# A change to a kernel

A Trainium2 kernel in raw Bass. Each change is traced through the code before it is run; then its result is given, and at the end why.

## The inputs

From the reference program:

~~~python
kernel_name = 'mk_adj_preln_d4_adj_256_8db07b'
~~~

The reference program's inputs, by name, type and shape:

~~~text
x: float32 [128, 64, 256]
adj: float32 [64, 64]
L0_gnn_Wg0: float32 [256, 256]
L0_gnn_bg0: float32 [256]
L0_gnn_Wg1: float32 [256, 256]
L0_gnn_bg1: float32 [256]
L0_gnn_Wih: float32 [4, 1024, 256]
L0_gnn_Whh: float32 [4, 1024, 256]
L0_gnn_bih: float32 [4, 1024]
L0_gnn_bhh: float32 [4, 1024]
L1_gnn_W_lin: float32 [256, 256]
L1_gnn_W_val: float32 [256, 256]
L1_gnn_a: float32 [4, 64]
L1_gnn_W_out: float32 [256, 256]
L1_gnn_src: int32 [512]
L1_gnn_dst: int32 [512]
L2_gnn_W1: float32 [512, 256]
L2_gnn_b1: float32 [512]
L2_gnn_g1: float32 [512]
L2_gnn_be1: float32 [512]
L2_gnn_W2: float32 [256, 512]
L2_gnn_b2: float32 [256]
L2_gnn_g2: float32 [256]
L2_gnn_be2: float32 [256]
L3_gnn_W: float32 [256, 256]
L3_gnn_a: float32 [512, 1]
~~~

## The kernel

This version passes the check below. Parts that the changes do not touch are left out, as marked.

~~~python
from contextlib import ExitStack
import concourse.bass as bass
from concourse import mybir
F32 = mybir.dt.float32
F32R = mybir.dt.float32r
I32 = mybir.dt.int32
ALU = mybir.AluOpType
ACT = mybir.ActivationFunctionType
AX = mybir.AxisListType
P = 128
BATCH, NODES, D = 128, 64, 256
ROWS = BATCH * NODES
KD = D // P
TILE_GRAPHS = P // NODES
GT = 4
GROWS = GT * P
NG = ROWS // GROWS
EDGES = 512
EC = EDGES // P
HEADS, DH = 4, 64
SKIPS = 4
SPILLS = 4
HID2 = 512
KH = HID2 // P
EPS = 1e-5
LOG_EPS = 1e-8
SLOTS = 32
# ... lines 28 to 37 left out
def f32(ap):
    return ap.bitcast(F32)
# ... lines 40 to 49 left out
    def sb(name, shape, dt=F32):
        at = -(-nc.sbuf_base // 32) * 32
        gap = -at % LINE // 4
        if gap:
            ctx.enter_context(nc.sbuf_tensor(name + "_gap", [P, gap], F32))
        return ctx.enter_context(nc.sbuf_tensor(name, shape, dt))
# ... lines 56 to 67 left out
class Placed:
    def __init__(self, nc, at, unit=LINE):
        self.nc, self.at, self.unit = nc, at, unit
    def __call__(self, name, shape, dt=F32):
        t = self.nc.alloc_sbuf_tensor_at(name, shape, dt, offset=self.at)
        words = 1
        for n in shape[1:]:
            words *= n
# ... lines 76 to 82 stand in the diff
        self.a = a
        sb = Placed(nc, self.ROWS_AT)
        self.x = [sb(f"l_x{b}", [P, GT, D]) for b in range(2)]
        self.w = [sb(f"l_w{b}", [P, KD, GROWS]) for b in range(2)]
        sb = Placed(nc, self.CONSTS_AT)
        self.hat = sb("l_hat", [P, NODES])
        cols = sb("l_cols", [P, 3 * KH + 3 * KD])
        self.cols, at = {}, 0
        for n, w in (("b1", KH), ("g1", KH), ("be1", KH), ("b2", KD), ("g2", KD), ("be2", KD)):
            self.cols[n] = cols[:, at:at + w]
            at += w
        sb = Placed(nc, self.RANK_AT)
        self.own, self.other = sb("l_own", [P, GROWS]), sb("l_other", [P, GROWS])
        sb = Placed(nc, self.ROWS_AT)
# ... lines 97 to 99 left out
        self.ident, self.ident_r = sb("l_ident", [P, P]), sb("l_ident_r", [P, P], F32R)
# ... lines 101 to 103 left out
        sb = Placed(nc, self.OPEN_AT)
# ... lines 105 to 109 left out
        self.opened = {n: core.sem("d_" + n) for n in "stats var_eps rstd_ready normed h_done hat_ready w1_hi_ready w1_ready".split()}
# ... lines 111 to 119 left out
        sb = Placed(core.nc, at)
# ... lines 121 to 124 left out
        self.tab, place = {}, {}
# ... lines 126 to 129 left out
        self.late = late
        sb = Placed(core.nc, place["both"])
# ... lines 132 to 136 left out
        sb = Placed(core.nc, at + self.BYTES, 32)
# ... lines 138 to 148 left out
        sb = Placed(core.nc, at + self.BYTES + 4 * NODES * NODES, 32)
# ... lines 150 to 157 left out
        self.landed, self.step = core.sem("t_landed"), core.sem("t_step")
        self.deg_ready, self.root_ready = core.sem("t_deg_ready"), core.sem("t_root_ready")
        self.products, self.rows, self.made = core.sem("t_products"), core.sem("t_rows"), core.sem("t_made")
# ... lines 161 to 174 left out
    def __init__(self, eng, sem, n=0):
        self.eng, self.sem, self.n = eng, sem, n
# ... lines 177 to 180 left out
def gcn_phase(core, x, w, bg, adj_t, HT, wih, lstm_first):
# ... lines 182 to 185 left out
    with ExitStack() as ctx:
        sb, ps = allocator(nc, ctx)
# ... lines 188 to 225 left out
        def half(it, s, b):
# ... lines 227 to 229 left out
        with nc.Block() as block:
# ... lines 231 to 263 left out
            def _(dve):
# ... lines 265 to 299 left out
                def weights():
# ... lines 301 to 320 left out
                def body(it):
                    more = not (isinstance(it, int) and it == NI - 1)
                    for s in range(1, STAGES - 1):
                        for b in range(NB):
# ... lines 325 to 330 left out
                            if not more and s == 2:
                                cols = slice(b * D, (b + 1) * D)
# ... lines 333 to 420 left out
        sb = Placed(core.nc, Late.ROWS_AT)
        self.hi, self.lo = (sb(f"b_xs{n}0", [P, KD, GROWS], F32R) for n in ("hi", "lo"))
        self.end = sb.at
# ... lines 424 to 427 left out
def lstm_phase(core, wih, whh, bih, bhh, HT, first, spill, spilled, x, tables, late):
    nc = core.nc
    NC4 = 4 * D
    I, F, G, O = range(4)
    SIG = {I: ACT.Sigmoid, F: ACT.Sigmoid, G: ACT.Tanh, O: ACT.Sigmoid}
    with ExitStack() as ctx:
        sb, ps = allocator(nc, ctx)
        raw = [first[0], sb("b_raw1", [P, KD, NC4])]
        w_hi, w_lo = ([None, [first[i], sb(f"b_w{n}11", [P, KD, NC4], F32R)]] for i, n in ((1, "hi"), (2, "lo")))
# ... lines 437 to 440 left out
        rows = first[3]
# ... lines 442 to 455 left out
        class Plan:
# ... lines 457 to 485 left out
            def windows(self, it, b, k, t):
                rows = HT[:, k, self.first * NODES:self.end * NODES]
# ... lines 488 to 506 left out
        with nc.Block() as block:
            @block.sync
            def _(sp):
# ... lines 510 to 516 left out
                rows = ROWS // SPILLS
# ... lines 518 to 535 left out
            def _(pe):
                for plan in plans:
                    slot = plan.p % 2
                    wait(pe, w_ready, w_count[plan.p - 1])
                    def body(it, plan=plan, slot=slot):
                        for t in range(plan.p):
                            for b in range(2):
                                for s in range(2):
# ... lines 544 to 553 left out
                                    for g in plan.order(t):
                                        c = slice(g * D + s * P, g * D + s * P + P)
                                        out = pG[s][:, g, 0:plan.n]
                                        pairs = [(0, xs_hi[b], xs_lo[b], k) for k in range(KD)]
# ... lines 558 to 606 left out
            def _(dve):
# ... lines 608 to 625 left out
                V, tab = nc.vector, tables.tab
# ... lines 627 to 651 left out
                    link(V.tensor_tensor(tables.eye2[:, :], tab["ident"][:, 0:NODES], tab["ident"][:, NODES:], ALU.add))
# ... lines 653 to 675 left out
                            last = V.tensor_copy(tab["sign"][r, k, col:col + 1], tables.sgn[r, k:k + 1])
                    link(last)
                def halves(hi, lo, full):
# ... lines 679 to 713 left out
                for plan, after in zip(plans, plans[1:] + [None]):
                    n, T = plan.n, plan.p
                    weights_later = T < SKIPS and plan.first == 0
                    def body(it, end=False, plan=plan, after=after, n=n, T=T, weights_later=weights_later):
                        for t in range(T):
                            for b in range(2):
# ... lines 720 to 760 left out
                                if weights_later and t == T - 1 and b == 0:
                                    wc = NC4 // plan.its
                                    cols = bass.ds(it * wc, wc)
# ... lines 764 to 779 left out
def edge_attention(core, x, x2, tables, h_rows, spilled, pairs, late):
    nc = core.nc
    NQ, QG, QT = 4, 32, 16
    GG = GT * TILE_GRAPHS
    NJ = QT // GT
    AHEAD = 2
    HG = GG // 2
    NH = QG // HG
# ... lines 788 to 815 stand in the diff
        NZ = 3
# ... lines 817 to 839 stand in the diff
            b = (KD * (GG * (m - 1) + i) + k) % NZ
            return pZ[b // KD][:, b % KD, :]
        def bank(m, t):
            if t % 2 == 0:
                return pU
            return pZ[1][:, 1, :] if m else pE
        def halves_of(G, h):
            return x2[G][:, HG // TILE_GRAPHS * (h % KD):HG // TILE_GRAPHS * (h % KD + 1), :]
        with nc.Block() as block:
            @block.sync
            def _(sp):
# ... lines 851 to 856 left out
                def keep(G, m):
# ... lines 858 to 865 left out
                def body(q, last=False):
                    if not last:
                        load(NJ * q + 4, 4)
                    keep(NJ * q + 3, 3)
                    if not last:
                        for m in range(4, 7):
                            load(NJ * q + m + 1, m + 1)
# ... lines 873 to 878 stand in the diff
                            sp.wait_ge(x1_out[b], 16 * NG // 2)
                            sp.dma_start(late.x[b][:, :, :], x2[b]).then_inc(late.x_in[b], 16)
                        for t, n in zip(late.w, ("w1", "w2")):
                            sp.dma_start(t[:, :, :].rearrange("p k c -> p (k c)"),
                                         late.a[n].rearrange("p k c -> p (k c)")).then_inc(late.w_in, 16)
                    for h in range(NH):
                        sp.wait_ge(sem["x2_done"], NH * q + h + 1)
# ... lines 886 to 888 left out
                    if not last:
                        w, lw = AHEAD * GT, (AHEAD + 1) * GG
                        ahead, now = (lin[:, n * P:(n + 1) * P].rearrange("p (s c) -> p s c", c=SLOTS)[:, :, 0:lw] for n in (1, 0))
                        sp.dma_start(now, ahead).then_inc(sem["moved"], 16)
                        sp.dma_start(vals[:, 0:w, :], vals[:, QT:QT + w, :]).then_inc(sem["moved"], 16)
# ... lines 894 to 905 left out
            def _(pool):
# ... lines 907 to 909 left out
                def root(q, m):
                    G = NJ * q + m
                    pool.wait_ge(sem["var_eps"], G + 1)
                    wait(pool, sem["normed"], G)
                    nc.gpsimd.tensor_tensor(rstd[:, :], ve[:, :], mhalf[:, :], ALU.pow).then_inc(sem["rstd_ready"], 1)
                def make_pairs(first, end):
# ... lines 916 to 922 stand in the diff
                def body(q, last=False):
                    for m in range(3, NJ if last else NJ + 3):
                        root(q, m)
                        if isinstance(q, int) and q == 0 and m in (3, 4):
# ... lines 927 to 933 left out
                pool.wait_ge(tables.made, ONE_HOT)
# ... lines 935 to 943 left out
            def _(pe):
                def turn_back(q, m):
# ... lines 946 to 948 left out
                    else:
                        wait(pe, sem["lin_done"], NJ * q + m)
                    if m == 3:
                        wait(pe, sem["x2_done"], NH * q - 1)
# ... lines 953 to 965 left out
                def linear(q, m):
                    G = NJ * q + m
# ... lines 968 to 974 left out
                def turn_linear(q, m):
                    pe.wait_ge(sem["lin_row"], NJ * q + m + 1)
                    for t in range(GT):
                        c = slice(t * P, (t + 1) * P)
                        last = nc.tensor.transpose(lin_bank(m, 1)[:, c], lin_row[:, c], tab["ident"][:, :])
                    last.then_inc(sem["lin_t"], 1)
                def project(q, m, t):
                    if m == 2 and t == 0:
                        wait(pe, sem["x2_done"], NH * q)
                    wait(pe, sem["s_lo"], QT * q + GT * m + t - 1)
                    c = slice(t * P, (t + 1) * P)
                    for k in range(KD):
                        last = mm3(nc, bank(m, t), hT_hi[m % 2][:, k, c], hT_lo[m % 2][:, k, c],
                                   tab["wqv_hi"][:, k, :], tab["wqv_lo"][:, k, :], k == 0, k == KD - 1)
                    last.then_inc(sem["u_mm"], 1)
                def gather(q, m, i):
                    gi = QG * q + GG * m + i
                    pe.wait_ge(sem["s_lo"], QT * q + GT * m + i // 2 + 1)
                    for k in range(KD):
# ... lines 994 to 1000 stand in the diff
                    if pair == 0 and m:
                        pe.wait_ge(sem["soft"], SOFT * q + 1)
                    at = SLOTS - 2 - 2 * pair
                    for k in range(KD):
# ... lines 1005 to 1061 stand in the diff
                    pe.wait_ge(sem["y_hi"], n + 1)
                    pe.wait_ge(sem["y_lo"], n + 1)
                    if h >= 2:
                        pe.wait_ge(sem["x2_done"], n - 1)
                    for t in range(GT // 2):
                        for k in range(KD):
                            c = slice((GT // 2 * k + t) * P, (GT // 2 * k + t + 1) * P)
                            last = mm3(nc, pO[b][:, t * D:(t + 1) * D], yT_hi[b][:, c], yT_lo[b][:, c],
                                       tab["wo_hi"][:, k, :], tab["wo_lo"][:, k, :], k == 0, k == KD - 1)
                    last.then_inc(sem["o_mm"], 1)
                def group(q, m, end=2 * NJ):
                    n = m + 2
                    for i in range(GG):
                        gather(q, m, i)
# ... lines 1076 to 1084 stand in the diff
                            score(q, m, i // 2 - 1)
                        elif i == 0 and m > 1:
                            score(q, m - 1, GG // 2 - 1)
                            if m == NJ:
                                add_linear(q)
                        if n < end:
                            if i == 0:
# ... lines 1092 to 1114 stand in the diff
                            sums(q, h + 1)
                        project_out(q, h)
                def sort_rows():
                    for i in range(2):
                        for c in range(EC):
                            last = nc.tensor.matmul(pZ[0][:, i, :], tables.spread[:, i, c, :], tables.perm[:, c, :],
                                                    start=c == 0, stop=c == EC - 1)
                    last.then_inc(tables.products, 1)
                def scale_row():
                    nc.tensor.matmul(pE[:, 0:NODES], tables.ones[:, :], tables.scaled[0:NODES, :], start=True, stop=True)\
                        .then_inc(tables.products, 1)
                def turn_rows():
                    pe.wait_ge(tables.rows, ROWS_KEPT)
                    for i, row in enumerate((s_row, d_row)):
                        for c in range(EC):
                            last = nc.tensor.transpose(pZ[1][:, i, c * P:(c + 1) * P], row[:, c * P:(c + 1) * P], tab["ident"][:, :])
                    last.then_inc(tables.products, 1)
                def choose():
                    pe.wait_ge(tables.made, SOURCES)
                    nc.tensor.matmul(pZ[0][0:NODES, 0, :], tables.adj2[0:NODES, :], oh_s[0:NODES, :], start=True, stop=True)\
                        .then_inc(tables.products, 1)
                def weigh():
                    pe.wait_ge(tables.made, PICKED)
                    nc.tensor.matmul(pZ[0][:, 1, :], tables.ones[:, :], picked, start=True, stop=True).then_inc(tables.products, 1)
# ... lines 1139 to 1147 left out
                pe.wait_ge(tables.rows, COLS_KEPT)
# ... lines 1149 to 1152 left out
                pe.wait_ge(tables.made, HAT)
# ... lines 1154 to 1158 left out
                pe.wait_ge(tables.made, WEIGHT)
# ... lines 1160 to 1164 left out
            def _(act):
                def hi_halves(q, m):
                    act.wait_ge(sem["t2"], NJ * q + m + 1)
                    nc.scalar.activation(hT_hi[m % 2][:, :, :], pT[:, :, :], ACT.Relu).then_inc(sem["h_hi"], 1)
                def copy_linear(q, m):
                    act.wait_ge(sem["lin_mm"], NJ * q + m + 1)
                    nc.scalar.activation(lin_row, lin_bank(m, 0), ACT.Copy).then_inc(sem["lin_row"], 1)
                def split_hi(q, m, t):
                    act.wait_ge(sem["u_mm"], QT * q + GT * m + t + 1)
                    made = bank(m, t).rearrange("p (a d) -> p a d", d=D)
                    for i, r in enumerate(halves):
                        gi = 2 * t + i
                        nc.scalar.activation(keys[r, gi, :], made[r, 0, :], ACT.Copy).then_inc(sem["s_hi"], 1)
                def relu(q, m, i):
                    for k in range(KD):
                        act.wait_ge(sem["z_mm"], KD * (QG * q + GG * m + i) + k + 1)
                        nc.scalar.activation(relu_rows[i % RB][:, k, :], gathered(m, i, k), ACT.Relu).then_inc(sem["r_done"], 1)
                def exponent(q):
                    act.wait_ge(sem["soft"], SOFT * q + 4)
# ... lines 1184 to 1190 stand in the diff
                    for i in range(GG):
                        relu(q, m, i)
                        if n < end:
                            if i == 5:
# ... lines 1195 to 1204 stand in the diff
                    for m in range(1, NJ if last else NJ + 1):
# ... lines 1206 to 1221 stand in the diff
                nc.scalar.activation(d_row, pZ[0][:, 1, :], ACT.Copy).then_inc(tables.rows, 1)
                act.wait_ge(tables.products, TURNED)
                nc.scalar.activation(tables.s_col[:, :], pZ[1][:, 0, 0:EDGES:P], ACT.Copy).then_inc(tables.rows, 1)
                nc.scalar.activation(tables.d_col[:, :], pZ[1][:, 1, 0:EDGES:P], ACT.Copy).then_inc(tables.rows, 1)
# ... lines 1226 to 1230 left out
                act.wait_ge(tables.made, WEIGHT)
                nc.scalar.activation(tab["log_w"][:, :], weight, ACT.Ln)
# ... lines 1233 to 1243 left out
            def _(dve):
                V = nc.vector
                def add_x(q, m):
                    G = NJ * q + m
                    dve.wait_ge(sem["t1"], G + 1)
                    V.tensor_tensor(xt[m % 2][:, :, :], pTr, xt[m % 2][:, :, :], ALU.add).then_inc(sem["x1_done"], 1)
                def measure(q, m):
                    G = NJ * q + m
# ... lines 1252 to 1257 left out
                def moments(q, m):
                    G = NJ * q + m
# ... lines 1260 to 1267 left out
                def normalise(q, m):
                    G = NJ * q + m
# ... lines 1270 to 1275 left out
                def lo_halves(q, m):
                    dve.wait_ge(sem["h_hi"], NJ * q + m + 1)
                    V.scalar_tensor_tensor(out=hT_lo[m % 2][:, :, :], in0=pT[:, :, :], scalar=0.0,
                                           in1=f32(hT_hi[m % 2][:, :, :]), op0=ALU.max, op1=ALU.subtract).then_inc(sem["h_lo"], 1)
                def split_lin(q, m):
                    G = NJ * q + m
# ... lines 1282 to 1284 left out
                    if m == NJ:
                        wait(dve, sem["moved"], 32 * q)
                    part = lin_bank(m, 1).rearrange("p (t s c) -> p c t s", t=GT, c=SLOTS)
                    rows = lin_cols(lin, m // NJ)
# ... lines 1289 to 1292 left out
                    last.then_inc(sem["lin_done"], 1)
                def split_lo(q, m, t):
                    T = QT * q + GT * m + t
                    dve.wait_ge(sem["s_hi"], TILE_GRAPHS * (T + 1))
                    if m == NJ and t == 0:
                        wait(dve, sem["moved"], 32 * q)
                    made = bank(m, t).rearrange("p (a d) -> p a d", d=D)
                    V.tensor_copy(vals[:, GT * m + t, :], made[:, 1, :])
                    for i in range(2):
                        gi, own, other = 2 * t + i, halves[i], halves[1 - i]
                        last = V.tensor_tensor(keys[other, gi, :], made[own, 0, :], f32(keys[own, gi, :]), ALU.subtract)
                    last.then_inc(sem["s_lo"], 1)
                def softmax_step(q, n):
                    w = [work[:, i, :] for i in range(4)]
                    cut = tab["cut"]
                    if n == 0:
                        dve.wait_ge(sem["e_mm"], q + 1)
                        ins = V.tensor_tensor(w[0], pE, tab["log_w"][:, :], ALU.add)
                    if n == 1:
                        ins = V.tensor_tensor_scan(w[1], cut[:, 0:EDGES], w[0], 0.0, ALU.add, ALU.max)
                    if n == 2:
# ... lines 1314 to 1337 stand in the diff
                        if n < end:
                            if i == 5:
                                lo_halves(q, n)
                            if i == GG - 1:
# ... lines 1342 to 1349 stand in the diff
                            split_lo(q, m + 1, i // 2)
                        if m == 0 and i == 2:
                            one_hot_columns()
                        if m == 0 and i == 6:
                            edge_cuts()
                        if n < end:
# ... lines 1356 to 1379 stand in the diff
                        part = x1[h % NR][:, :, :].rearrange("p a d -> p (a d)")
                        V.tensor_tensor(part, pO[h % 2], part, ALU.add).then_inc(sem["x2_done"], 1)
                    lo_of_sums(0)
                    for h in range(NH):
# ... lines 1384 to 1417 left out
                def first_hat():
                    dve.wait_ge(opened["stats"], 2)
                    V.tensor_tensor(late.ve[:, :], late.ve[:, :], late.mv[:, :, 1], ALU.add).then_inc(opened["var_eps"], 1)
# ... lines 1421 to 1437 left out
                link = Chain(dve, tables.step, tables.links)
                def one_hot_rows():
                    dve.wait_ge(tables.rows, ROWS_KEPT)
                    V.tensor_scalar(oh_s, s_row, tables.node_col[:, 0:1], None, ALU.is_equal).then_inc(tables.made, 1)
                    link(V.tensor_scalar(oh_d, d_row, tables.node_col[:, 0:1], None, ALU.is_equal))
                def edge_rows():
                    V.tensor_tensor(tab["both"][:, :], oh_s, oh_d, ALU.add)
                    dve.wait_ge(tables.products, CHOSEN)
                    V.tensor_tensor(picked, pZ[0][0:NODES, 0, :], oh_d[0:NODES, :], ALU.mult).then_inc(tables.made, 1)
                    V.scalar_tensor_tensor(out=late.hat[:, :], in0=tables.an_t2[:, :], scalar=tables.dcol[:, 0:1],
                                           in1=pE[:, 0:NODES], op0=ALU.mult, op1=ALU.mult).then_inc(tables.made, 1)
                def edge_cuts():
# ... lines 1450 to 1455 stand in the diff
                    V.tensor_scalar(weight, pZ[0][:, 1, :], LOG_EPS, None, ALU.add).then_inc(tables.made, 1)
                def one_hot_columns():
                    dve.wait_ge(tables.rows, COLS_KEPT)
                    for c in range(EC):
                        V.tensor_scalar(tab["src"][:, c, :], tables.iota_row[:, 0:NODES], tables.s_col[:, c:c + 1], None, ALU.is_equal)
                        last = V.tensor_scalar(tab["dst"][:, c, :], tables.iota_row[:, 0:NODES], tables.d_col[:, c:c + 1], None,
                                               ALU.is_equal)
                    last.then_inc(tables.made, 1)
# ... lines 1464 to 1489 left out
        sb, _ = allocator(core.nc, ctx)
        sb("t_tables", [P, Tables.BYTES // 4])
        edge_attention(core, x, x2, tables, h_rows, spilled, pairs, late)
def conv_first(core, x2, H1, st1, mv1, W2, mhalf, late):
    nc = core.nc
    NI = NG // 2
    with ExitStack() as ctx:
        sb, ps = allocator(nc, ctx)
# ... lines 1498 to 1506 left out
        pA = [ps(f"d_pA{b}", [P, KD, GROWS]) for b in range(2)]
        pW = ps("d_pW", [P, KH, GROWS])
        names = "half_set step agg_mm g_hi_done g_lo_done w1_mm h1_done".split()
        sem = {n: core.sem("d_" + n) for n in names}
        sem.update(late.opened)
        H1g = H1.rearrange("p k (g c) -> p k g c", c=GROWS)
        with nc.Block() as block:
# ... lines 1514 to 1563 left out
            def _(act):
                act.wait_ge(late.cols_in, 16 * len(late.cols))
                def keep(g, first, end):
# ... lines 1567 to 1588 left out
            def _(dve):
                V = nc.vector
                link = Chain(dve, sem["step"])
# ... lines 1592 to 1615 left out
                link = Chain(dve, sem["step"])
                def split_w2():
                    hi, lo = W2
# ... lines 1619 to 1645 left out
def conv_second(core, a, x2, H1, mv, st2, mv2, W2, mhalf, late):
    nc = core.nc
    NI = NG // 2
    with ExitStack() as ctx:
        sb, ps = allocator(nc, ctx)
# ... lines 1651 to 1653 left out
        scale, shift, moved = sb("f_scale", [P, KH]), sb("f_shift", [P, KH]), sb("f_moved", [P, KH])
# ... lines 1655 to 1659 left out
        sem = {n: core.sem("f_" + n) for n in names}
# ... lines 1661 to 1667 left out
        with nc.Block() as block:
# ... lines 1669 to 1690 left out
                pool.wait_ge(sem["halves"], 1)
                nc.gpsimd.tensor_tensor(late.w_lo[:, :, :], late.w_raw[:, :, :], f32(late.w_hi[:, :, :]), ALU.subtract)
            @block.vector
            def _(dve):
                V = nc.vector
                link = Chain(dve, sem["step"])
# ... lines 1697 to 1702 left out
                def split(g, b):
                    dve.wait_ge(sem["relu_done"], g + 1)
                    wait(dve, sem["o_mm"], g - 1)
                    V.tensor_copy(r_hi[b][:, :, :], r[b][:, :, :]).then_inc(sem["hi_done"], 1)
                    dve.wait_ge(sem["hi_done"], g + 1)
                    V.tensor_tensor(r_lo[b][:, :, :], r[b][:, :, :], f32(r_hi[b][:, :, :]), ALU.subtract)\
                        .then_inc(sem["lo_done"], 1)
# ... lines 1710 to 1729 left out
                def last_weights():
                    pair = slice(S1, 2 * S2, S2)
# ... lines 1732 to 1735 left out
                    for h in range(TILE_GRAPHS):
                        rows = slice(h * NODES, (h + 1) * NODES)
# ... lines 1738 to 1761 left out
            def _(act):
# ... lines 1763 to 1771 left out
                def keep(g, b):
# ... lines 1773 to 1775 left out
                        act.wait_ge(sem["o_mm"], g + 1)
# ... lines 1777 to 1781 left out
                            act.wait_ge(sem["o_mm"], NG)
# ... lines 1783 to 1796 left out
                            nc.scalar.activation(late.w_hi[:, :, :], late.w_raw[:, :, :], ACT.Copy).then_inc(sem["halves"], 1)
# ... lines 1798 to 1820 left out
                        last.then_inc(sem["o_mm"], 1)
                both_ends(pe, NI, body)
def dense_attention(core, x2, out, H1, mv2, mhalf, late):
    nc = core.nc
    NI = NG // NX
    with ExitStack() as ctx:
        sb, ps = allocator(nc, ctx)
        ident, ident_r, w_hi, w_lo, wa_hi, wa_lo, mask = (late.ident, late.ident_r, late.w_hi, late.w_lo, late.wa_hi, late.wa_lo,
                                                          late.mask)
        g2, be2, own, other = late.cols["g2"], late.cols["be2"], late.own, late.other
        ve2, rstd2 = sb("e_ve2", [P, KD]), sb("e_rstd2", [P, KD])
        scale, shift, moved = sb("e_scale", [P, KD]), sb("e_shift", [P, KD]), sb("e_moved", [P, KD])
# ... lines 1833 to 1837 left out
        hT_hi, hT_lo = ([sb(f"e_hT{n}{b}", [P, KD, GROWS], F32R) for b in range(2)] for n in ("hi", "lo"))
        v = [sb(f"e_v{b}", [P, GT, D]) for b in range(2)]
        e = sb("e_e", [P, GT, NODES])
        top, total, inv = sb("e_top", [P, GT]), sb("e_total", [P, GT]), [sb(f"e_inv{b}", [P, GT]) for b in range(2)]
        prob = sb("e_prob", [P, GT, P])
        probT = sb("e_probT", [P, GT, P])
        pT = ps("e_pT", [P, KD, GROWS])
# ... lines 1845 to 1855 left out
        sem = {n: core.sem("e_" + n) for n in names}
# ... lines 1857 to 1860 left out
        SOFT = 5
# ... lines 1862 to 1868 left out
        with nc.Block() as block:
            @block.sync
            def _(sp):
                def step(g, b):
# ... lines 1873 to 1897 left out
            def _(pe):
                def rows(g):
# ... lines 1900 to 1919 left out
                def rank_rows(g, b):
                    hi, lo = hT_hi[b % 2], hT_lo[b % 2]
# ... lines 1922 to 1928 left out
                def score(g):
                    pe.wait_ge(sem["own_done"], g + 1)
                    pe.wait_ge(sem["other_done"], g + 1)
                    nc.tensor.matmul(pS[:, :, :].rearrange("p t r -> p (t r)"), ident_r[:, :],
                                     mask[:, :, :].rearrange("p t r -> p (t r)"), start=True, stop=False)
                    for t in range(GT):
                        c = slice(t * P, (t + 1) * P)
                        last = nc.tensor.matmul(pS[:, t, :], own[:, c], other[:, c], start=False, stop=t == GT - 1)
                    last.then_inc(sem["s_mm"], 1)
                def project(g, b, tiles):
                    hi, lo = hT_hi[b % 2], hT_lo[b % 2]
# ... lines 1940 to 1953 left out
                    last.then_inc(sem["o_mm"], 1)
                def turn_prob(g):
                    pe.wait_ge(sem["exp_done"], 2 * g + 2)
# ... lines 1957 to 2002 left out
                act.wait_ge(sem["step"], 3)
# ... lines 2004 to 2016 left out
                    wait(act, sem["exp_done"], 2 * g)
# ... lines 2018 to 2021 left out
                    act.wait_ge(sem["soft"], SOFT * g + 3)
                    wait(act, sem["t3"], g)
                    for r in blocks:
                        nc.scalar.activation(prob[r, :, r], e[r, :, :], ACT.Exp).then_inc(sem["exp_done"], 1)
                    act.wait_ge(sem["w_mm"], g + 1)
                    wait(act, sem["o_mm"], g - 1)
# ... lines 2028 to 2036 left out
                link = Chain(dve, sem["step"])
# ... lines 2038 to 2070 left out
                    dve.wait_ge(sem["o_mm"], g + 1)
# ... lines 2072 to 2088 left out
                    def link(ins):
                        n[0] += 1
                        ins.then_inc(sem["soft"], 1)
                        dve.wait_ge(sem["soft"], SOFT * g + n[0])
# ... lines 2093 to 2105 left out
                    dve.wait_ge(sem["exp_done"], 2 * g + 2)
# ... lines 2107 to 2123 left out
        sb, _ = allocator(core.nc, ctx)
        H1 = sb("H1", [P, KH, ROWS])[:, :, :]
        small = sb("half", [P, GT + 2 * KH + 2 * KD])
# ... lines 2127 to 2135 left out
def build(nc, args):
    with ExitStack() as ctx:
        core = Core(nc, ctx)
# ... lines 2139 to 2143 left out
        with ExitStack() as first:
            at = -(-nc.sbuf_base // 32) * 32
            HT = first.enter_context(nc.sbuf_tensor("HT", [P, KD, ROWS], F32))[:, :, :]
# ... lines 2147 to 2200 left out
~~~

## The check

Each version is built for the chip and then run in the instruction-level simulator with its race detector on. The run must end, and the outputs must be finite and agree with the reference within bounds. A version can fail by a data race, a semaphore race, a deadlock, NaN or inf, wrong values, a read of memory that it has not written, or a refusal by the build. The simulator fills memory that was never written with NaN and refuses most reads of bytes that still belong to an earlier tile.

## Change 1, to the kernel above

~~~diff
--- before.py
+++ after.py
@@ -76,7 +76,7 @@
         self.at += -(-4 * words // self.unit) * self.unit
         return t
 class Late:
-    ROWS_AT, CONSTS_AT, RANK_AT = 212864, 212352, 208256
+    ROWS_AT, CONSTS_AT, RANK_AT = 212864, 212480, 208256
     OPEN_AT, OPEN_END = 162304, 179712
     def __init__(self, core, a):
         nc = core.nc
@@ -788,28 +788,32 @@
     with ExitStack() as ctx:
         sb, ps = allocator(nc, ctx)
         tab = tables.tab
-        by_dst = sb("c_by_dst", [P, NODES, NODES])
+        HN = NODES // 2
+        by_dst = sb("c_by_dst", [P, P, HN])
         mhalf, unused = sb("c_mhalf", [P, GT]), sb("c_unused", [P, 1])
         xt, hst, landed = late.x, late.w, late.landed
         st, mv, ve, rstd = sb("c_st", [P, GT, 6]), sb("c_mv", [P, GT, 2]), sb("c_ve", [P, GT]), sb("c_rstd", [P, GT])
         hT_hi, hT_lo = ([sb(f"c_hT{n}{b}", [P, KD, GROWS], F32R) for b in range(2)] for n in ("hi", "lo"))
+        work = sb("c_work", [P, 4, EDGES])
+        sb("c_work_gap", [P, (late.OPEN_AT - 4 * QT * D - nc.sbuf_base) // 4])
+        vals = sb("c_vals", [P, QT + AHEAD * GT, D])
         keys = sb("c_keys", [P, GG, D], F32R)
-        vals = sb("c_vals", [P, QT + AHEAD * GT, D])
         lin = sb("c_lin", [P, 2 * P])
         RB = 4
+        assert nc.sbuf_base == late.OPEN_END
         dense_rows = sb("c_relu", [P, RB * KD * EDGES])
         relu_rows = [dense_rows[:, b * KD * EDGES:(b + 1) * KD * EDGES].rearrange("p (k c) -> p k c", k=KD) for b in range(RB)]
         def lin_cols(v, block):
             return v[:, block * P:(block + 1) * P].rearrange("p (i k t h) -> p i k t h", i=2, k=KD, h=2)
-        work = sb("c_work", [P, 4, EDGES])
-        weights = [sb(f"c_attn{n}", [P, EC, P], F32R) for n in ("hi", "lo")]
-        full = dense_rows[:, :]
+        keep = sb("c_keep", [P, EDGES])[:, :]
+        weights = sb("c_attn", [P, EC, 2, P], F32R)
+        crossed = dense_rows[:, :].rearrange("p (t d) -> p t d", d=D)
         s_row, d_row, oh_s, oh_d = (work[:, i, :] for i in range(4))
         picked, weight = dense_rows[0:NODES, 0:EDGES], dense_rows[:, EDGES:2 * EDGES]
         lin_row = sb("c_lin_row", [P, GROWS])[:, :]
         yT_hi, yT_lo = ([t[1][:, b, :] for b in range(2)] for t in (hT_hi, hT_lo))
-        def by_graph(ap):
-            return ap.rearrange("p (a g c) -> p g a c", g=TILE_GRAPHS, c=NODES)
+        def by_half(ap):
+            return ap.rearrange("p (a b c) -> p b a c", b=2, c=HN)
         NR = 4
         x1 = [sb(f"c_x1{b}", [P, HG // TILE_GRAPHS, D]) for b in range(NR)]
         pT = ps("c_pT", [P, KD, GROWS])
@@ -817,23 +821,23 @@
         pZ = [ps(f"c_pZ{b}", [P, KD, EDGES]) for b in range(2)]
         pU, pE = (ps("c_" + n, [P, EDGES])[:, :] for n in ("pU", "pE"))
         pTr = pT[:, :, :].rearrange("p k (a d) -> p (k a) d", d=D)
-        pD = [pZ[b // KD][:, b % KD, :] for b in range(2 * KD)]
-        pA = [pT[:, b, :] for b in range(2)]
+        NF = 8
+        FP = HN // NF
+        pD = [pZ[b][:, :, :].rearrange("p k (i s) -> p (k i) s", s=2 * P) for b in range(2)]
         pYT = [pZ[b][:, :, 0:KD * P] for b in range(2)]
         pO = [pT[:, 0, :], pU]
         names = ("half_set t1 x1_done stats var_eps rstd_ready normed t2 h_hi h_lo u_mm s_hi  s_lo "
                  "lin_mm lin_row lin_t lin_done z_mm r_done e_mm soft exp_done at_mm "
-                 "at_hi at_lo pairs_made full_mm inverse full_done dst_mm dst_done yT_mm y_hi y_lo o_mm x2_done moved").split()
+                 "at_hi at_lo pairs_made scored full_mm dst_hi dst_done crossed yT_mm y_hi y_lo o_mm x2_done moved").split()
         sem = {n: core.sem("c_" + n) for n in names}
         x1_out = [core.sem(f"c_x1_out{b}") for b in range(2)]
         x1_moved = [core.sem(f"c_x1_moved{b}") for b in range(NR)]
         NP = EC * 2
-        NF = NODES * NODES // EDGES
-        IF = NODES // NF
-        SOFT = 4 + 2 * NF
-        TINY = 1e-30
-        total, inv = work[:, 2, 0:NODES], work[:, 2, NODES:2 * NODES]
+        SOFT = 8
+        MOST = 1e30
         halves = (slice(0, NODES), slice(NODES, P))
+        def places(n):
+            return by_dst[:, :, n * FP:(n + 1) * FP].rearrange("p s i -> p i s")
         def lin_bank(m, part):
             return (pT if m else pZ[1])[:, part, :]
         def gathered(m, i, k):
@@ -873,6 +877,10 @@
                             keep(NJ * q + m, m)
                     for h in range(NR):
                         fetch(q, h)
+                    sp.wait_ge(sem["scored"], q + 1)
+                    sp.wait_ge(sem["s_lo"], QT * q + QT)
+                    for own, other in (halves, halves[::-1]):
+                        sp.dma_start(crossed[other, :, :], vals[own, 0:QT, :]).then_inc(sem["crossed"], 16)
                     if last:
                         sp.wait_ge(sem["t2"], NG)
                         for b in range(2):
@@ -916,7 +924,7 @@
                     for n in range(first, end):
                         c, half = n // 2, slice(n % 2 * NODES // 2, (n % 2 + 1) * NODES // 2)
                         shape = [P, NODES // 2, NODES]
-                        nc.gpsimd.tensor_tensor(pairs[:, c, :].rearrange("p (i j) -> p i j", j=NODES)[:, half, :],
+                        nc.gpsimd.tensor_tensor(pairs[:, c, :].rearrange("p (i b j) -> p b i j", b=2, j=NODES)[:, n % 2],
                                                 tab["src"][:, c, half].unsqueeze(2).to_broadcast(shape),
                                                 tab["dst"][:, c, :].unsqueeze(1).to_broadcast(shape),
                                                 ALU.mult).then_inc(sem["pairs_made"], 1)
@@ -994,7 +1002,7 @@
                         wait(pe, sem["r_done"], KD * gi + k + 1 - NZ)
                         nc.tensor.matmul(gathered(m, i, k), keys[:, i, k * P:(k + 1) * P], tab["both"][:, :],
                                          start=True, stop=True).then_inc(sem["z_mm"], 1)
-                def score(q, m, u):
+                def score(q, m, u, end=False):
                     pair = (GG * m + 2 * u) % QG // 2
                     if pair == 0 and not m:
                         pe.wait_ge(sem["s_lo"], GT)
@@ -1005,57 +1013,52 @@
                         for i in (2 * u, 2 * u + 1):
                             pe.wait_ge(sem["r_done"], KD * (QG * q + GG * m + i) + k + 1)
                             rows = SLOTS * (2 * (i % 2) + k)
-                            nc.tensor.matmul(pE[rows:rows + SLOTS, :], tab["sign"][:, k, at:at + SLOTS],
-                                             relu_rows[i % RB][:, k, :], start=pair == 0, stop=False)
+                            last = nc.tensor.matmul(pE[rows:rows + SLOTS, :], tab["sign"][:, k, at:at + SLOTS],
+                                                    relu_rows[i % RB][:, k, :], start=pair == 0, stop=False)
+                    if end:
+                        last.then_inc(sem["scored"], 1)
                 def add_linear(q):
                     pe.wait_ge(sem["lin_done"], NJ * q + NJ)
                     wait(pe, sem["moved"], 32 * q)
                     nc.tensor.matmul(pE, lin[:, 0:P], f32(tab["both"][:, :]), start=False, stop=True).then_inc(sem["e_mm"], 1)
                 def turn_attention(q):
-                    pe.wait_ge(sem["exp_done"], q + 1)
+                    pe.wait_ge(sem["soft"], SOFT * q + SOFT)
                     for c in range(EC):
                         last = nc.tensor.transpose(pT[:, 0, c * P:(c + 1) * P], work[:, 1, c * P:(c + 1) * P], tab["ident"][:, :])
                     last.then_inc(sem["at_mm"], 1)
                 def fill(q, n, last):
-                    if n == NZ and not last:
-                        pe.wait_ge(sem["s_lo"], QT * q + GT * (NJ + AHEAD))
                     if n == 0:
                         pe.wait_ge(sem["pairs_made"], NP)
                         pe.wait_ge(sem["at_hi"], q + 1)
                         pe.wait_ge(sem["at_lo"], q + 1)
-                    if n >= 2 * KD:
-                        pe.wait_ge(sem["full_done"], NF * q + n - 2 * KD + 1)
-                    cols = slice(n * EDGES, (n + 1) * EDGES)
-                    for i, w in enumerate(weights):
-                        for c in range(EC):
-                            last = nc.tensor.matmul(pD[n % (2 * KD)], w[:, c, :], pairs[:, c, cols],
-                                                    start=i == 0 and c == 0, stop=i == 1 and c == EC - 1)
-                    last.then_inc(sem["full_mm"], 1)
-                def turn_full(q, n, last):
-                    if n == 1:
-                        pe.wait_ge(sem["lin_done"], NJ * q + (NJ if last else NJ + 3))
-                    pe.wait_ge(sem["full_done"], NF * q + n + 1)
+                    if n == 1 and not last:
+                        pe.wait_ge(sem["s_lo"], QT * q + GT * (NJ + AHEAD))
                     if n >= 2:
                         pe.wait_ge(sem["dst_done"], NF * q + n - 1)
-                    for i in range(IF):
-                        node = n * IF + i
-                        for r in halves:
-                            last = nc.tensor.matmul(pA[n % 2][r, i * NODES:(i + 1) * NODES],
-                                                    full[:, node * NODES:(node + 1) * NODES], tab["ident"][:, r],
-                                                    start=True, stop=True)
-                    last.then_inc(sem["dst_mm"], 1)
+                    for i in range(FP):
+                        node = (FP * n + i) * P
+                        for c in range(EC):
+                            made = nc.tensor.matmul(pD[n % 2][:, i, :], pairs[:, c, node:node + P],
+                                                    weights[:, c, :, :].rearrange("p h s -> p (h s)"),
+                                                    start=c == 0, stop=c == EC - 1)
+                    made.then_inc(sem["full_mm"], 1)
                 def sums(q, h):
                     if h == 0:
                         pe.wait_ge(sem["dst_done"], NF * q + NF)
+                        pe.wait_ge(sem["crossed"], 32 * q + 32)
                     for u in range(HG // TILE_GRAPHS):
                         t = HG // TILE_GRAPHS * h + u
                         for k in range(KD):
                             for i, rows in enumerate(halves):
                                 head = TILE_GRAPHS * k + i
-                                for g, r in enumerate(halves):
-                                    last = nc.tensor.matmul(pYT[h % 2][rows, g, k * P + u * NODES:k * P + (u + 1) * NODES],
-                                                            vals[r, t, head * DH:(head + 1) * DH],
-                                                            by_dst[r, SLOTS * k + 2 * t + i, :], start=True, stop=True)
+                                cols = slice(head * DH, (head + 1) * DH)
+                                for g in range(TILE_GRAPHS):
+                                    slot = NODES * g + SLOTS * k + 2 * t + i
+                                    at = HN * (TILE_GRAPHS * (HG // TILE_GRAPHS * k + u) + g)
+                                    for b, r in enumerate(halves):
+                                        last = nc.tensor.matmul(pYT[h % 2][rows, b, at:at + HN],
+                                                                (vals if b == g else crossed)[r, t, cols],
+                                                                by_dst[r, slot, :], start=True, stop=True)
                     last.then_inc(sem["yT_mm"], 1)
                 def project_out(q, h):
                     b, n = h % 2, NH * q + h
@@ -1076,9 +1079,6 @@
                         if n < end:
                             if i == 5:
                                 turn(q, n)
-                            if m == NJ and i == GG - 1:
-                                turn_linear(q, n)
-                                turn_attention(q)
                         if m + 1 < end and i % 2:
                             project(q, m + 1, i // 2)
                         if i and i % 2 == 0:
@@ -1092,23 +1092,18 @@
                                 turn_back(q, n)
                             if i == 6:
                                 linear(q, n)
-                            if m < NJ and i == GG - 1:
+                            if i == GG - 1:
                                 turn_linear(q, n)
                 def body(q, last=False):
                     top = NJ - 1 if last else NJ
                     for m in range(1, top + 1):
                         group(q, m, NJ if last else 2 * NJ)
-                    score(q, top, GG // 2 - 1)
+                    score(q, top, GG // 2 - 1, end=True)
                     if last:
                         add_linear(q)
-                        turn_attention(q)
-                    fill(q, 0, last)
-                    fill(q, 1, last)
-                    for n in range(2, NF):
+                    turn_attention(q)
+                    for n in range(NF):
                         fill(q, n, last)
-                        turn_full(q, n - 2, last)
-                    turn_full(q, NF - 2, last)
-                    turn_full(q, NF - 1, last)
                     sums(q, 0)
                     for h in range(NH):
                         if h + 1 < NH:
@@ -1184,7 +1179,7 @@
                     nc.scalar.activation(work[:, 1, :], work[:, 0, :], ACT.Exp).then_inc(sem["exp_done"], 1)
                 def hi_of_attention(q):
                     act.wait_ge(sem["at_mm"], q + 1)
-                    nc.scalar.activation(weights[0][:, :, :].rearrange("p c s -> p (c s)"), pT[:, 0, :], ACT.Copy)\
+                    nc.scalar.activation(weights[:, :, 0, :], pT[:, 0, :].rearrange("p (c s) -> p c s", s=P), ACT.Copy)\
                         .then_inc(sem["at_hi"], 1)
                 def group(q, m, end=2 * NJ):
                     n = m + 2
@@ -1195,10 +1190,8 @@
                                 hi_halves(q, n)
                             if i == 6:
                                 copy_linear(q, n)
-                        if m == NJ and i == 5:
+                        if m == NJ and i == 4:
                             exponent(q)
-                        if m == NJ and i == GG - 1:
-                            hi_of_attention(q)
                         if m + 1 < end and i % 2:
                             split_hi(q, m + 1, i // 2)
                 def body(q, last=False):
@@ -1206,16 +1199,15 @@
                         group(q, m, NJ if last else 2 * NJ)
                     if last:
                         exponent(q)
-                        hi_of_attention(q)
+                    hi_of_attention(q)
                     for n in range(NF):
-                        act.wait_ge(sem["dst_mm"], NF * q + n + 1)
-                        nc.scalar.activation(by_dst[:, :, n * IF:(n + 1) * IF], pA[n % 2].rearrange("p (i s) -> p s i", s=NODES),
-                                             ACT.Copy).then_inc(sem["dst_done"], 1)
+                        act.wait_ge(sem["full_mm"], NF * q + n + 1)
+                        nc.scalar.activation(places(n), pD[n % 2][:, :, 0:P], ACT.Copy).then_inc(sem["dst_hi"], 1)
                     for h in range(NH):
                         act.wait_ge(sem["yT_mm"], NH * q + h + 1)
                         if h >= 2:
                             act.wait_ge(sem["o_mm"], NH * q + h - 1)
-                        nc.scalar.activation(by_graph(yT_hi[h % 2]), pYT[h % 2].rearrange("p g (a c) -> p g a c", c=NODES), ACT.Copy)\
+                        nc.scalar.activation(by_half(yT_hi[h % 2]), pYT[h % 2].rearrange("p b (a c) -> p b a c", c=HN), ACT.Copy)\
                             .then_inc(sem["y_hi"], 1)
                 act.wait_ge(tables.products, SORTED)
                 nc.scalar.activation(s_row, pZ[0][:, 0, :], ACT.Copy).then_inc(tables.rows, 1)
@@ -1314,24 +1306,25 @@
                         ins = V.tensor_tensor_scan(w[2][:, ::-1], cut[:, EDGES:0:-1], w[1][:, ::-1], 0.0, ALU.add, ALU.max)
                     if n == 3:
                         ins = V.tensor_tensor(w[0], w[0], w[2], ALU.subtract)
+                    if n == 4:
+                        dve.wait_ge(sem["exp_done"], q + 1)
+                        ins = V.tensor_tensor_scan(w[2], keep, w[1], 0.0, ALU.mult, ALU.add)
+                    if n == 5:
+                        ins = V.tensor_tensor_scan(w[3][:, ::-1], cut[:, EDGES:0:-1], w[2][:, ::-1], 0.0, ALU.add, ALU.max)
+                    if n == 6:
+                        ins = V.reciprocal(w[3], w[3])
+                    if n == 7:
+                        ins = V.scalar_tensor_tensor(out=w[1], in0=w[3], scalar=MOST, in1=w[1], op0=ALU.min, op1=ALU.mult)
                     ins.then_inc(sem["soft"], 1)
                     dve.wait_ge(sem["soft"], SOFT * q + n + 1)
                 def lo_of_attention(q):
                     dve.wait_ge(sem["at_hi"], q + 1)
-                    V.tensor_tensor(weights[1][:, :, :].rearrange("p c s -> p (c s)"), pT[:, 0, :],
-                                    f32(weights[0][:, :, :].rearrange("p c s -> p (c s)")), ALU.subtract).then_inc(sem["at_lo"], 1)
-                def share(q, n):
-                    rows, nodes = pD[n % (2 * KD)].rearrange("p (i j) -> p i j", j=NODES), slice(n * IF, (n + 1) * IF)
-                    at = SOFT * q + 4 + 2 * n
-                    dve.wait_ge(sem["full_mm"], NF * q + n + 1)
-                    V.tensor_reduce(total[:, nodes], rows, AX.X, ALU.add).then_inc(sem["soft"], 1)
-                    dve.wait_ge(sem["soft"], at + 1)
-                    V.tensor_scalar(total[:, nodes], total[:, nodes], TINY, None, ALU.max).then_inc(sem["soft"], 1)
-                    dve.wait_ge(sem["soft"], at + 2)
-                    V.reciprocal(inv[:, nodes], total[:, nodes]).then_inc(sem["inverse"], 1)
-                    dve.wait_ge(sem["inverse"], NF * q + n + 1)
-                    V.tensor_tensor(full[:, n * EDGES:(n + 1) * EDGES].rearrange("p (i j) -> p i j", j=NODES), rows,
-                                    inv[:, nodes].unsqueeze(2).to_broadcast([P, IF, NODES]), ALU.mult).then_inc(sem["full_done"], 1)
+                    V.tensor_tensor(weights[:, :, 1, :], pT[:, 0, :].rearrange("p (c s) -> p c s", s=P),
+                                    f32(weights[:, :, 0, :]), ALU.subtract).then_inc(sem["at_lo"], 1)
+                def add_low(q, n):
+                    dve.wait_ge(sem["dst_hi"], NF * q + n + 1)
+                    V.tensor_tensor(places(n), pD[n % 2][:, :, P:2 * P], places(n), ALU.add).then_inc(sem["dst_done"], 1)
+                STEPS = ((1, 1), (2, 2), (2, 3), (5, 4), (6, 5), (7, 6), (7, 7))
                 def group(q, m, end=2 * NJ):
                     n = m + 2
                     for i in range(GG):
@@ -1342,8 +1335,6 @@
                                 split_lin(q, n)
                         if m == NJ and i == 0:
                             softmax_step(q, 0)
-                        if m == NJ and i == GG - 1:
-                            lo_of_attention(q)
                         if n < end and i == 3:
                             normalise(q, n)
                         if m + 1 < end and i % 2:
@@ -1356,24 +1347,23 @@
                             for at, part in ((0, add_x), (0, measure), (1, moments)):
                                 if i == at:
                                     part(q, n)
-                        if m == NJ and i == 2:
-                            softmax_step(q, 1)
-                        if m == NJ and i == 4:
-                            softmax_step(q, 2)
-                            softmax_step(q, 3)
+                        if m == NJ:
+                            for at, step in STEPS:
+                                if i == at:
+                                    softmax_step(q, step)
                 def body(q, last=False):
                     for m in range(1, NJ if last else NJ + 1):
                         group(q, m, NJ if last else 2 * NJ)
                     if last:
-                        for n in range(4):
+                        for n in range(SOFT):
                             softmax_step(q, n)
-                        lo_of_attention(q)
+                    lo_of_attention(q)
                     for n in range(NF):
-                        share(q, n)
+                        add_low(q, n)
                     def lo_of_sums(h):
                         dve.wait_ge(sem["y_hi"], NH * q + h + 1)
-                        V.tensor_tensor(by_graph(yT_lo[h % 2]), pYT[h % 2].rearrange("p g (a c) -> p g a c", c=NODES),
-                                        by_graph(f32(yT_hi[h % 2])), ALU.subtract).then_inc(sem["y_lo"], 1)
+                        V.tensor_tensor(by_half(yT_lo[h % 2]), pYT[h % 2].rearrange("p b (a c) -> p b a c", c=HN),
+                                        by_half(f32(yT_hi[h % 2])), ALU.subtract).then_inc(sem["y_lo"], 1)
                     def add_out(h):
                         dve.wait_ge(sem["o_mm"], NH * q + h + 1)
                         dve.wait_ge(x1_moved[h % NR], 32 * ((NH // NR) * q + h // NR) + 16)
@@ -1450,6 +1440,7 @@
                     V.memset(tab["cut"][:, 0:1], 0.0)
                     V.memset(tab["cut"][:, EDGES:], 0.0)
                     link(V.tensor_tensor(tab["cut"][:, 1:EDGES], s_row[:, 1:], s_row[:, 0:EDGES - 1], ALU.is_equal))
+                    link(V.tensor_copy(keep, tab["cut"][:, 0:EDGES]))
                     link(V.tensor_scalar(tab["cut"][:, :], tab["cut"][:, :], 1.0, BIG, ALU.subtract, ALU.mult))
                 def edge_weight():
                     dve.wait_ge(tables.products, WEIGHED)
~~~

### Trace

1. Inventory, in diff order.
- `Late.CONSTS_AT` 212352 → 212480 (`l_hat`, `l_cols`).
- `by_dst` becomes [P, 128, 32]. `work` moves up with a gap after it, `vals` now precedes `keys`, and an assert on `OPEN_END` is new. `keep` is new, `weights` is one tile, and `crossed` aliases `dense_rows`.
- `pD` is [P,4,256] over each `pZ`. NF=8, FP=4, SOFT=8. Semaphores `scored`, `dst_hi`, `crossed` are new; `inverse`, `full_done`, `dst_mm` go.
- SP: two DMAs fill `crossed`.
- Pool: the layout of `pairs` becomes (i b j).
- PE: `score` gains `end`; `turn_attention` waits on `soft`; `fill` and `sums` are rewritten; `turn_full` is gone.
- ACT: `exponent` at i=4, `hi_of_attention` after the groups, `places(n)` copies.
- DVE: softmax steps 4 to 7, `add_low`, a `keep` copy in `edge_cuts`.

2. Space. `l_own` and `l_other` end at 208256+4096 = 212352, below 212480. `l_cols` starts at 212480+256 = 212736 and holds 72 bytes, ending at 212808, below 212864. `vals` starts at 162304−16384 = 145920 and takes 24576 → 170496; `keys` 8192 → 178688; `lin` 1024 → 179712 = `OPEN_END`, so the assert agrees. After it: relu 16384 → 196096, keep 2048 → 198144, attn 4096 → 202240, lin_row 2048 → 204288, four x1 tiles of 2048 → 212480 = `CONSTS_AT`. The upper part fits exactly. The base below `c_work` depends on omitted allocations, so whether the gap is non-negative cannot be summed.

3. Is the edge-space softmax right? `keep` is copied while `cut` holds 1 for "same source as the previous edge" and 0 otherwise; the following line turns it into 0 / −BIG. Step 4 does state = keep·state + exp, a prefix sum restarted per source. Step 5 walks backwards with `cut[:, EDGES:0:-1]`, entries 512..1, taking the segment maximum, which is the total because exponentials are not negative. The segment maximum was subtracted in step 3, so the total is at least about 1 and step 6 is finite. Step 7 writes `w[1]`, which `turn_attention` reads after `soft` ≥ 8q+8. Values close.

4. Can the interleaving deadlock? In group m=NJ, DVE finishes step 3 at i=2, ACT runs `exponent` at i=4 waiting for 8q+4, and DVE step 4 waits at i=5 for `exp_done`. ACT needs nothing from DVE's i=5 before i=4. DVE's `split_lin` at i=7 needs `turn_linear`, now ahead of `turn_attention` and free of `soft`. PE waits for 8q+8 only after the group. In the last body DVE runs steps 0 to 7 in a row, ACT supplies the exponent after soft 8q+4, and PE has already issued `add_linear`. No cycle.

5. `fill`. Pairs column = 128·i + 64·b + j, with source 32b+i; 32·128 = 4096 fits. For n=0 the nodes are 0..3, for n=3 they are 12..15, for n=7 they are 28..31. Output rows are (b, j), columns hi slots 0..127 and lo 128..255. Two nodes share a 2 KiB bank, but node i=0 has closed before node i=1 opens. The Trainium skill's PSUM page says `first_mm` clears bits, not data, so the first result stays. Reuse at n≥2 waits `dst_done` ≥ 8q+n−1, meaning n−2 is finished. At n=1, `pZ[1][:,1]` also served `bank(m,t)`: `s_lo` ≥ 16q+24 covers m=5, t=3; in the last body the gather at m=3, i=7 already waited 16q+16. Closed.

6. `places(n)`: ACT writes, DVE waits `dst_hi` and adds the lo part, then posts `dst_done`. ACT's next write of `by_dst` follows its waits on all eight `yT_mm`. `weights` is rewritten after ACT waited all eight `full_mm`. `pT[:,0]` is overwritten by `pO[0]` only after `at_hi` and `at_lo`. `pT[:,1]` is next used by `turn_back` at m=3, which waits `lin_done` ≥ 4q+3, the count that the preceding q's m=6 produces. Closed.

7. `sums`. For graph g and source half b, the needed product is over partitions r=b. If b==g it reads `vals[r]`; otherwise `crossed[r]`, which holds the other half's rows. Slot = 64g+32k+2t+i matches score rows 32(2(i%2)+k). Columns 32·(2(2k+u)+g) match `by_half`, giving yT column 128(2k+u)+64g+32b+c. Row tile b always writes bank b, so the different-row-tile collision is avoided. Closed.

8. `crossed` against relu rows. SP waits `scored` ≥ q+1, put on the last score matmul; PE is in order, so all relu rows have been read. The next relu follows ACT's wait for all `yT_mm`, hence after `sums`. PE waits 32q+32, the full count of both DMAs. Closed on the destination.

9. `crossed` source: `vals[own, 0:QT, :]`. Who wrote slots 0..15 for body q? Slots 8..15 come from DVE `split_lo` m=2,3, covered by `s_lo` ≥ 16q+16. Slots 0..7 come, for q>0, from the previous body's DMA `sp.dma_start(vals[:, 0:w, :], vals[:, QT:QT + w, :]).then_inc(sem["moved"], 16)` with w=8. Does anything make SP know that `moved` reached 32q?
- q=0: no earlier move; DVE wrote the slots.
- q=1: PE calls `add_linear` at m==NJ, i==0, with `wait(pe, sem["moved"], 32 * q)` = 32; this precedes `score(q, 4, 3, end=True)`, so `scored` ≥ 2 carries it. Ordered.
- q=2: the same with 64. Ordered.
- q=3, last: top=3. The code is `score(q, top, GG // 2 - 1, end=True)` and only then `if last: add_linear(q)`. The wait for 96 comes after the `scored` increment.

10. Does another path carry 96 in the last body? `s_lo` ≥ 64 comes from DVE, whose `moved` waits sit under `if m == NJ and t == 0` and `if m == NJ` in `split_lin`. The last body projects only to m=3 and n stops below 4, so DVE's latest such wait was in q=2, for 64. The printed waits of PE in the last groups are `lin_done`, `x2_done`, `s_lo`, `r_done`, `lin_row`; `x2_done` precedes the q=2 move rather than following it. SP issued the move but prints no wait on `moved`. Lines 858-865, 886-888 and 953-965 are left out and are not guessed at.

11. Does the shared SP queue order them? The Trainium skill's DMA page says no: a DMA that reads what an earlier one wrote can see stale data even on the same engine and queue, and only the completion semaphore orders it. So the q=3 `crossed` reads of `vals[:, 0:8]` are unordered with the writes of the q=2 move. Before the change the readers of those slots were `sums` matmuls, behind `add_linear` on PE; the new reader bypasses that. In time the move is probably finished long before, so the values would likely be right; a detector that follows waits would still report the pair.

12. Weighing. Layout, softmax, fill, sums and the pipelines close. The open fault is the read-after-write between two SP DMAs on `vals` slots 0..7 in the last body, missing in the printed waits. The unsummed gap below `c_work` is a smaller risk. The forecast is a data race found when q=3 issues the `crossed` copies.

Verdict before the run: it fails with a data race (chance of passing: 38 in 100).

### Result

The version failed with a data race.

~~~text
RaceCondition: Single-core race (core 0)
READ(c_vals) without proper synchronization with prior op WRITE(c_vals) that updates c_moved to 96, but this READ only waited on c_moved >= 64. Both are SDMA packets (numbered per (queue, engine) ring, over the whole run, in the order their producers registered them): prior is packets on HWDGE queue of SP (qSPDynamicHW) engines 0,1,2,3,4,5,6,7,8,9,10,11,12,13,14,15 (#163 on engine 0); current is packets on HWDGE queue of SP (qSPDynamicHW) engines 0,1,2,3,4,5,6,7,8,9,10,11,12,13,14,15 (#169 on engine 0): the two DMAs spray these bytes over their engines differently (or the simulator does not kn [cut]
Prior Instruction I-6846 :  SP DMACopy out=[dt.float32@c_vals_set:[[6144, 128], [1, 2048]]] in=[dt.float32@c_vals_set+4096:[[6144, 128], [1, 2048]]] queue=qSPDynamicHW mode=Copy oob_is_err=True cce_op=AluOpType.bypass single_packet=False ant_dge_precooked=False  update:S[c_moved]+=16
Current Instruction I-6865 :  SP DMACopy wait:S[c_s_lo]>=64 out=[dt.float32@c_relu_set+262144:[[4096, 64], [1, 4096]]] in=[dt.float32@c_vals_set:[[6144, 64], [1, 4096]]] queue=qSPDynamicHW mode=Copy oob_is_err=True cce_op=AluOpType.bypass single_packet=False ant_dge_precooked=False  update:S[c_crossed]+=16
~~~

## Trying a fix

Steps 9 to 11 found this. The last update of `c_moved` to 96 belongs to prior I-6846, body 2's move into `vals` slots 0..7; I-6865 is body 3's `crossed` copy, known only to follow 64. SP must itself await 32q. The message's engine note is cut.

~~~diff
--- before.py
+++ after.py
@@ -880,4 +880,5 @@
                     sp.wait_ge(sem["scored"], q + 1)
                     sp.wait_ge(sem["s_lo"], QT * q + QT)
+                    wait(sp, sem["moved"], 32 * q)
                     for own, other in (halves, halves[::-1]):
                         sp.dma_start(crossed[other, :, :], vals[own, 0:QT, :]).then_inc(sem["crossed"], 16)
~~~

Each earlier body adds 16 twice, so 32q is exactly the count of all moves issued before body q; body 3 waits for 96 before either `crossed` copy. Those moves need nothing later, so no cycle arises, and body q's own moves are issued after this wait. `wait` serves q = 0 as it does on PE. No space changes. The remaining risk is a second fault hidden behind this one, such as the values, which the stopped run never compared. Chance of passing: 77 in 100.

The patched version passed the check.

The run confirms that the added wait closes the race and that no second fault lay behind it; the patched version was not run on a chip. It cures the fault: SP itself now waits for body 2's move before reading. In bodies 1 and 2 `scored` already carried that order, so the wait adds none there, and no part of the change is given up. A `moved` wait on PE before the last body's final `score` would serve too.

## Why change 1 failed

The rule is in the Trainium skill's DMA page: a DMA that reads bytes an earlier DMA writes is ordered only by a wait for the full completion count, even on one queue. Before the change, the readers of these slots were matmuls in `sums`, which PE issued after `add_linear` and its `moved` wait. A chip is exposed to stale data, though much work lies between the two copies; not run there.

The trace in hindsight. Steps 9 to 11 decided it, and they hold. The doubt in step 2 about the gap below `c_work` is settled, since the version was built and ran. Step 10 rested on printed waits with some SP and PE lines left out; the count that the message gives for the read confirms that those lines supply nothing more. Step 6 took the branch of `turn_back` that waits on `lin_done`, whose condition is left out; the patched version reports nothing there.

To carry over. When a new DMA reads a buffer that an earlier DMA refilled, follow the refill's completion count to the new issuing engine in every body, the peeled last one included, where a borrowed semaphore may be posted before the wait it is meant to carry.
